# A change to a kernel

A Trainium2 kernel in raw Bass. Each change is traced through the code before it is run; then its result is given, and at the end why.

## The inputs

From the reference program:

~~~python
kernel_name = 'mk_vit_tower_postln_d1_tok_img256_r4_991035'
~~~

The reference program's inputs, by name, type and shape:

~~~text
x: float32 [16, 3, 128, 128]
L0_tok_conv_w: float32 [64, 3, 16, 16]
L0_tok_conv_b: float32 [64]
L0_tok_ln_w: float32 [64]
L0_tok_ln_b: float32 [64]
L0_tok_qkv_w: float32 [192, 64]
L0_tok_qkv_b: float32 [192]
L0_tok_proj_w: float32 [64, 64]
L0_tok_proj_b: float32 [64]
L0_tok_ff_w1: float32 [256, 64]
L0_tok_ff_b1: float32 [256]
L0_tok_ff_w2: float32 [64, 256]
L0_tok_ff_b2: float32 [64]
L0_attn_Wq: float32 [64, 64]
L0_attn_bq: float32 [64]
L0_attn_Wk: float32 [64, 64]
L0_attn_bk: float32 [64]
L0_attn_Wv: float32 [64, 64]
L0_attn_bv: float32 [64]
L0_attn_beta: float32 [2]
L0_ffn_ln1_w: float32 [64]
L0_ffn_ln2_w: float32 [64]
L0_ffn_wq: float32 [64, 64]
L0_ffn_wk: float32 [32, 64]
L0_ffn_wv: float32 [32, 64]
L0_ffn_wo: float32 [64, 64]
L0_ffn_router_w: float32 [8, 64]
L0_ffn_w1: float32 [8, 170, 64]
L0_ffn_w2: float32 [8, 64, 170]
L0_ffn_w3: float32 [8, 170, 64]
~~~

## The kernel

This version passes the check below. Parts that the changes do not touch are left out, as marked.

~~~python
from contextlib import ExitStack
import concourse.bass as bass
from concourse import mybir
ALU = mybir.AluOpType
ACT = mybir.ActivationFunctionType
AX = mybir.AxisListType.X
F32 = mybir.dt.float32
F32R = mybir.dt.float32r
BF16 = mybir.dt.bfloat16
P = 128
B, C, IMG, PATCH = 16, 3, 128, 16
GRID = IMG // PATCH
N = GRID * GRID
D = 64
HALF = 64
COLS = B * N * D // P
HC = COLS // 2
KCH = C * PATCH * PATCH // P
W8 = B // 2
HEADS, HD = 8, 8
FF = 256
FH, FHD, FKV = 4, 16, 2
NE, HID = 8, 170
REST = HID - P
PER = P // REST
RESTS = [list(range(e, min(e + PER, NE))) for e in range(0, NE, PER)]
CH = NE + len(RESTS)
DOWN = NE * D + NE * D
EPS = 1e-5
EPS_RMS = 1e-6
PACK_A = dict(ident=P, conv=KCH * D, conv_b=D, pos=N, ln_w=1, ln_b=1)
PACK_B = dict(ff1=FF, ff1_b=2, ff2=2 * D, ff2_b=1, wq=P, wk=P, wv=P, proj=P, bq=1, bk=1, bv=1, bp=1,
              head_mask=HEADS)
PACK_C = dict(aq=P, ak=P, av=P, abq=1, abk=1, abv=D, beta=2, cosines=2 * N,
              fq=P, fq_turned=P, fk=P, fk_turned=P, fv=2 * FKV * FHD, fo=P, router=NE, rope_cos=N, rope_sin=N,
              causal=FH * N, fhead_mask=FH, rank=NE, ln1=1, ln2=1)
PACK_D = dict(up=2 * CH * P)
PACK_E = dict(down=DOWN)
def width(pack):
    return sum(pack.values())
def columns(pack, name):
    at = 0
    for key, n in pack.items():
        if key == name:
            return slice(at, at + n)
        at += n
    raise KeyError(name)
def build(nc, x, pack_a, pack_b, pack_c, pack_d, pack_e, out):
    with ExitStack() as ctx:
        def sb(name, shape, dt=F32):
            return ctx.enter_context(nc.sbuf_tensor(name, shape, dt))
        made = {}
        def sem(name):
            if name not in made:
                made[name] = ctx.enter_context(nc.semaphore(name))
            return made[name]
        PS = ctx.enter_context(nc.psum_tensor("PS", [P, 8, 512], F32))
        A = sb("pack_a_sb", [P, width(PACK_A)])
        Bp = sb("pack_b_sb", [P, width(PACK_B)])
        Cp = sb("pack_c_sb", [P, width(PACK_C)])
        up_w = sb("up_w", [P, 2 * CH * P])
        up_hi = sb("up_hi", [P, 2 * CH * P], F32R)
        up_lo = sb("up_lo", [P, 2 * CH * P], F32R)
        down_w = sb("down_w", [P, DOWN])
        def a(name):
            return A[:, columns(PACK_A, name)]
        def b(name):
            return Bp[:, columns(PACK_B, name)]
        def c(name):
            return Cp[:, columns(PACK_C, name)]
        shared_x = sb("shared_x", [P, KCH * 1024])
        shared_p = sb("shared_p", [P, 4 * COLS])
        shared_f = sb("shared_f", [P, 4 * COLS])
        VO1 = 2 * W8 * 4 * P
        shared_h = sb("shared_h", [P, max(VO1 + W8 * HEADS * N, CH * 2 * COLS)])
        x_sb = shared_x[:, :].rearrange("q (k c) -> q k c", k=KCH)
        patches = shared_p[:, :].rearrange("q (k c) -> q k c", k=2)
        x_patches = shared_f[:, :].rearrange("q (k c) -> q k c", k=2)
# ... lines 79 to 93 left out
        h2 = sb("h2", [P, COLS])
        h3 = sb("h3", [P, COLS])
        q_diag = sb("q_diag", [P, W8, 2, N])
        kf = sb("kf", [P, COLS])
        vo = shared_h[:, 0:VO1].rearrange("q (p t c d) -> q p t c d", p=2, t=W8, c=4)
        k_heads = shared_h[:, VO1:VO1 + W8 * HEADS * N].rearrange("q (w h n) -> q w h n", w=W8, h=HEADS)
        top = sb("top", [P, 2, HEADS])
        shifted = sb("shifted", [P, 2, COLS])
        probs = sb("probs", [P, 2, COLS])
        recip = sb("recip", [HALF, 2, COLS])
        attended = sb("attended", [P, COLS])
        bias = sb("bias", [P, N])
        q2_diag = sb("q2_diag", [P, W8, 2, N])
        k2 = sb("k2", [P, COLS])
        v2 = sb("v2", [P, W8, D + 1])
        s2 = sb("s2", [P, COLS])
        s2_top = sb("s2_top", [P, W8])
        s2_shift = sb("s2_shift", [P, COLS])
        p2 = sb("p2", [P, 4, P])
        r2 = sb("r2", [P, W8])
# ... lines 114 to 118 left out
        rope = shared_f[:, :].rearrange("q (k c) -> q k c", k=4)
        kr = sb("kr", [P, COLS])
        q3_diag = sb("q3_diag", [P, W8, 2, N])
        VO3 = 2 * W8 * FKV * P
        vo3 = shared_x[:, 0:VO3].rearrange("q (p t c d) -> q p t c d", p=2, t=W8, c=FKV)
        k3_heads = shared_x[:, VO3:VO3 + W8 * FH * N].rearrange("q (w h n) -> q w h n", w=W8, h=FH)
        causal_bf = sb("causal_bf", [P, FH * N], BF16)
        ident_bf = sb("ident_bf", [P, P], BF16)
        attended3 = attended
# ... lines 128 to 131 left out
        xf = sb("xf", [P, 2, COLS], F32R)
        router_s = sb("router_s", [P, NE])
        router_hi = sb("router_hi", [P, NE], F32R)
        router_lo = sb("router_lo", [P, NE], F32R)
        gate = shared_p[:, 0:2 * COLS].rearrange("q (k c) -> q k c", k=2)
        hh = shared_h[:, 0:CH * 2 * COLS].rearrange("q (c s t) -> q c s t", c=CH, s=2)
        small = {k: sb("r_" + k, [P, 8, NE]) for k in
                 ("shift", "exp", "prob", "same1", "rank1", "one1", "prob2", "same2", "rank2", "one2",
# ... lines 140 to 142 left out
        weighted = shared_p[:, 2 * COLS:].rearrange("q (k e d) -> q k e d", k=2, e=NE)
# ... lines 144 to 146 left out
        def tiles(t):
            return t[:, :].rearrange("q (t d) -> q t d", d=D)
        def half(t, g):
            return t[:, g * HC:(g + 1) * HC]
        def diagonal(t, h2, p, g, chunks, step, wide, ones):
            row = t.shape[1]
            per = chunks * P
            return bass.AP(t, (HALF * h2) * row + p * W8 * per + g * 4 * per + h2 * wide + ones * D,
                           [[row, HALF], [per, 4], [step, chunks], [1, wide]])
        def vo_part(h2, p, g, ones=0):
            return diagonal(shared_h, h2, p, g, 4, P + 2 * HD, HD, ones)
        def vo3_part(h2, p, g, ones=0):
            return diagonal(shared_x, h2, p, g, FKV, P + 2 * FHD, FHD, ones)
        block = ctx.enter_context(nc.Block())
        @block.sync
        def _(sp):
            def load_x(k):
                ch, ph = k // 2, k % 2
                rows = x[:, ch].rearrange("b (i r) w -> b i (r w)", i=GRID)[:, :, ph * 1024:(ph + 1) * 1024]
                sp.dma_start(x_sb[:, k, :], rows).then_inc(sem(f"x_loaded{k}"), 16)
            sp.dma_start(A[:, :], pack_a).then_inc(sem("pack_a_loaded"), 16)
            for k in range(KCH):
                load_x(k)
            sp.dma_start(Bp[:, :], pack_b).then_inc(sem("pack_b_loaded"), 16)
            sp.dma_start(up_w[:, :], pack_d).then_inc(sem("up_w_loaded"), 16)
            sp.dma_start(Cp[:, :], pack_c).then_inc(sem("pack_c_loaded"), 16)
            sp.dma_start(down_w[:, :], pack_e).then_inc(sem("down_w_loaded"), 16)
            for s in range(2):
                sp.wait_ge(sem("out_normed"), s + 1)
                dst = out.rearrange("(s u p) n d -> s u (p n) d", s=2, p=2)[s].rearrange("u q d -> q u d")
                sp.dma_start(dst, out_sb[:, s]).then_inc(sem("stored"), 16)
            sp.wait_ge(sem("stored"), 32)
        @block.tensor
        def _(pe):
# ... lines 181 to 198 left out
                m.then_inc(sem("conv_summed"), 1)
            def ffn(name, src, u_banks):
                for g in range(2):
                    pe.wait_ge(sem(name + "_in"), g + 1)
                    for m in range(2):
                        for s in range(2):
                            r = slice(HALF * s, HALF * s + HALF)
                            t = mm(PS[:, u_banks[g] + s, m * HC:(m + 1) * HC], b("ff1")[r, m * P:(m + 1) * P],
                                   src[r, g * HC:(g + 1) * HC], start=True, stop=True)
                    t.then_inc(sem(name + "_up"), 1)
                for g in range(2):
                    pe.wait_ge(sem(name + "_gelu"), 2 * g + 2)
                    for s in range(2):
                        r = slice(HALF * s, HALF * s + HALF)
                        for m in range(2):
                            t = mm(PS[r, 6 + g, 0:HC], b("ff2")[:, m * D:(m + 1) * D],
                                   hidden[:, m, s, g * HC:(g + 1) * HC], start=(m == 0), stop=(m == 1))
                    t.then_inc(sem(name + "_down"), 1)
            def values(src, w, wide, bank, g):
                for u in (2 * g, 2 * g + 1):
                    at = (u % 2) * 2 * wide
                    t = mm(PS[:, bank, at:at + 2 * wide], src[:, u * P:(u + 1) * P], w, start=True, stop=True)
                return t
# ... lines 222 to 244 left out
            def scores1(w):
                if w % 4 == 0:
                    pe.wait_ge(sem("q1_act"), w // 4 + 1)
                    pe.wait_ge(sem("q1_dve"), w // 4 + 1)
                    pe.wait_ge(sem("k1_act"), w // 4 + 1)
                    pe.wait_ge(sem("k1_dve"), w // 4 + 1)
                if w >= 2:
                    pe.wait_ge(sem("att1_shifted"), w - 1)
                mm(PS[:, 6 + w % 2, :], q_diag[:, w].rearrange("q s n -> q (s n)"),
                   k_heads[:, w].rearrange("q h n -> q (h n)"), start=True, stop=True).then_inc(sem("att1_scores"), 1)
            def turn1(w):
                pe.wait_ge(sem("att1_shifted"), w + 1)
                if w >= 2:
                    pe.wait_ge(sem("att1_probs"), w - 1)
                for ch in range(4):
                    t = tp(PS[:, w % 2, ch * P:(ch + 1) * P], shifted[:, w % 2, ch * P:(ch + 1) * P], ident)
                t.then_inc(sem("att1_turned"), 1)
            def mix1(w):
                if w % 4 == 0:
                    pe.wait_ge(sem("v1_act"), w // 4 + 1)
                    pe.wait_ge(sem("v1_dve"), w // 4 + 1)
                pe.wait_ge(sem("att1_probs"), w + 1)
                for s in range(2):
                    at = ((w % 4) * 2 + s) * D
                    for ch in range(4):
                        t = mm(PS[:, 4 + w // 4, at:at + D], vo[:, w % 2, (w // 2) * 2 + s, ch],
                               probs[:, w % 2, ch * P + s * HALF:ch * P + (s + 1) * HALF],
                               start=(ch == 0), stop=(ch == 3))
                t.then_inc(sem("att1_mixed"), 1)
            pe.wait_ge(sem("vo_made"), 1)
            for w in range(W8 + 2):
# ... lines 276 to 278 left out
                    turn1(w - 1)
                if w >= 2:
                    mix1(w - 2)
            def project1(g):
                pe.wait_ge(sem("att1_ready"), g + 1)
                mm(PS[:, 2 + g, 0:HC], b("proj"), half(attended, g),
                   start=True, stop=True).then_inc(sem("proj_mm"), 1)
            project1(0)
            project1(1)
            ffn("ffn2", h2, (0, 4))
            pe.wait_ge(sem("pack_c_loaded"), 16)
            for g in range(2):
                pe.wait_ge(sem("h3_ready"), g + 1)
                cols = slice(g * HC, (g + 1) * HC)
                mm(PS[:, 4 * g, 0:HC], c("aq"), h3[:, cols], start=True, stop=True).then_inc(sem("q2_mm"), 1)
                mm(PS[:, 4 * g + 1, 0:HC], c("ak"), h3[:, cols], start=True, stop=True).then_inc(sem("k2_mm"), 1)
                values(h3, c("av"), D, 4 * g + 2, g).then_inc(sem("v2_mm"), 1)
                for u in (2 * g, 2 * g + 1):
# ... lines 297 to 346 left out
            def turn3(i):
                pe.wait_ge(sem("att3_shifted"), i + 1)
                if i >= 2:
                    pe.wait_ge(sem("att3_probs"), i - 1)
                for n in range(4):
                    t = tp(PS[:, 2 + 4 * (i % 2), n * P:(n + 1) * P], shifted[:, i % 2, n * P:(n + 1) * P], ident)
                t.then_inc(sem("att3_turned"), 1)
            def mix3(i):
                if i % 2 == 0:
                    pe.wait_ge(sem("v3_ready"), i // 2 + 1)
                pe.wait_ge(sem("att3_probs"), i + 1)
                for w in (2 * i, 2 * i + 1):
                    for s in range(2):
                        at = ((w % 4) * 2 + s) * D
                        for ch in range(FKV):
                            n = (w % 2) * FKV + ch
                            t = mm(PS[:, 3 + 4 * (w // 4), at:at + D], vo3[:, w % 2, (w // 2) * 2 + s, ch],
                                   probs[:, i % 2, n * P + s * HALF:n * P + (s + 1) * HALF],
                                   start=(ch == 0), stop=(ch == FKV - 1))
                t.then_inc(sem("att3_mixed"), 1)
            pe.wait_ge(sem("causal_made"), 1)
            pe.wait_ge(sem("ident_bf_made"), 1)
# ... lines 369 to 372 left out
                    turn3(i)
                if i >= 1:
                    mix3(i - 1)
            for g in range(2):
                pe.wait_ge(sem("att3_ready"), g + 1)
                values(attended3, c("fo"), D, 4 * g, g).then_inc(sem("fo_mm"), 1)
            for g in range(2):
                pe.wait_ge(sem("parts_ready"), g + 1)
# ... lines 381 to 393 left out
            for s in range(2):
                for ch in range(CH):
                    n = s * CH + ch
                    if n >= 2:
                        pe.wait_ge(sem("hh_ready"), n - 1)
                    for v in range(2):
                        at = (2 * ch + v) * P
                        mm(PS[:, 3 + 3 * (n % 2) + v, :], up_hi[:, at:at + P], xf[:, s, :], start=True, stop=False)
                        t = mm(PS[:, 3 + 3 * (n % 2) + v, :], up_lo[:, at:at + P], xf[:, s, :], start=False, stop=True)
                        t.then_inc(sem("up_mm"), 1)
            pe.wait_ge(sem("down_w_loaded"), 16)
            for n in range(8):
                s, u = n // 4, n % 4
                if n % 4 == 0:
                    pe.wait_ge(sem("hh_ready"), CH * (s + 1))
                if n == 3:
                    pe.wait_ge(sem("logits_read"), 1)
                if n >= 4:
                    pe.wait_ge(sem("tile_weighted"), n - 3)
                bank = (0, 1, 5, 2)[n % 4]
                tok = slice(u * P, (u + 1) * P)
                for ex in range(NE):
                    mm(PS[:, bank, ex * D:(ex + 1) * D], hh[:, ex, s, tok], down_w[:, ex * D:(ex + 1) * D],
                       start=(ex == 0), stop=False, skip_group_check=True)
                for r, experts in enumerate(RESTS):
                    cols = slice(experts[0] * D, (experts[-1] + 1) * D)
                    t = mm(PS[:, bank, cols], hh[:, NE + r, s, tok], down_w[:, NE * D + cols.start:NE * D + cols.stop],
                           start=False, stop=True, skip_group_check=True)
                t.then_inc(sem("down_mm"), 1)
        @block.scalar
        def _(act):
            f = nc.scalar.activation
            for k in range(KCH):
                act.wait_ge(sem("patches_turned"), 2 * k + 1)
                if k >= 2:
                    act.wait_ge(sem("conv_summed"), k - 1)
                f(patches[:, k % 2, 0:512], PS[:, 2 * (k % 2), :], ACT.Copy).then_inc(sem("patches_copied_act"), 1)
            def squares_of(name, src):
                for g in range(2):
                    act.wait_ge(sem(name + "_centred"), g + 1)
                    f(half(squares, g), half(src, g), ACT.Square).then_inc(sem(name + "_squared"), 1)
            def gelus(name, u_banks):
                for g in range(2):
                    act.wait_ge(sem(name + "_up"), g + 1)
                    for m in range(2):
                        f(hidden[:, m, :, g * HC:(g + 1) * HC],
                          PS[:, u_banks[g]:u_banks[g] + 2, m * HC:(m + 1) * HC],
                          ACT.Gelu_apprx_tanh, bias=b("ff1_b")[:, m:m + 1]).then_inc(sem(name + "_gelu"), 1)
# ... lines 442 to 448 left out
            for g in range(2):
# ... lines 450 to 459 left out
                if g == 0:
                    act.wait_ge(sem("vo_made"), 1)
                act.wait_ge(sem("v1_mm"), g + 1)
                src = PS[HALF:P, 4 + g, 0:HC].rearrange("q (t c e d) -> q t c e d", t=4, c=4, e=2)
                for h2_ in range(2):
# ... lines 465 to 467 left out
            for w in range(W8):
                act.wait_ge(sem("att1_turned"), w + 1)
                if w >= 2:
                    act.wait_ge(sem("att1_mixed"), w - 1)
                f(probs[:, w % 2, :], PS[:, w % 2, :], ACT.Exp, scale=scale1).then_inc(sem("att1_probs"), 1)
            gelus("ffn2", (0, 4))
            act.wait_ge(sem("pack_c_loaded"), 16)
            for g in range(2):
                ws = slice(4 * g, 4 * g + 4)
                cols = slice(g * HC, (g + 1) * HC)
                act.wait_ge(sem("q2_mm"), g + 1)
                for s in range(2):
                    r = slice(HALF * s, HALF * s + HALF)
# ... lines 481 to 483 left out
            for g in range(2):
                act.wait_ge(sem("att2_turned"), g + 1)
                f(p2[:, 2 * g:2 * g + 2, :], PS[:, 4 * g + 1, 0:HC].rearrange("q (u n) -> q u n", n=P),
                  ACT.Exp).then_inc(sem("att2_probs"), 1)
# ... lines 488 to 493 left out
            for g in range(2):
# ... lines 495 to 502 left out
                t.then_inc(sem("v3_ready"), 1)
                act.wait_ge(sem("kr_ready"), g + 1)
                for h in range(FH):
                    t = f(k3_heads[:, 4 * g:4 * g + 4, h, :], half(kr, g).rearrange("q (w n) -> q w n", n=N),
# ... lines 507 to 509 left out
            for i in range(4):
                act.wait_ge(sem("att3_turned"), i + 1)
                if i >= 2:
                    act.wait_ge(sem("att3_mixed"), i - 1)
                f(probs[:, i % 2, :], PS[:, 2 + 4 * (i % 2), :], ACT.Exp, scale=scale3).then_inc(sem("att3_probs"), 1)
            squares_of("rms2", h5)
            act.wait_ge(sem("parts_turned"), 1)
            f(xf[:, 0, :], PS[:, 1, :], ACT.Copy).then_inc(sem("xf_ready"), 1)
            act.wait_ge(sem("logits_read"), 1)
            f(small["exp"][:, :, :], small["shift"][:, :, :], ACT.Exp).then_inc(sem("router_exp"), 1)
            for n in range(2 * CH):
                act.wait_ge(sem("up_mm"), 2 * n + 1)
                if n >= 2:
                    act.wait_ge(sem("hh_ready"), n - 1)
                f(gate[:, n % 2, :], PS[:, 3 + 3 * (n % 2), :], ACT.Silu).then_inc(sem("gated"), 1)
            for s in range(2):
                act.wait_ge(sem("lnf_centred"), s + 1)
                f(half(squares, s), half(centred, s), ACT.Square).then_inc(sem("lnf_squared"), 1)
        @block.gpsimd
        def _(pool):
            g_ = nc.gpsimd
            g_.memset(minus_half[:, :], -0.5).then_inc(sem("minus_half_made"), 1)
            g_.memset(q_diag[:, :, :, :], 0.0)
            g_.memset(q2_diag[:, :, :, :], 0.0)
            g_.memset(q3_diag[:, :, :, :], 0.0)
            g_.memset(v2[:, :, D:D + 1], 1.0).then_inc(sem("zeros_made"), 1)
            g_.memset(vo[:, :, :, :, :], 0.0).then_inc(sem("vo_zero"), 1)
            for n in range(8):
                pool.wait_ge(sem("vo_zero"), n + 1)
                g_.memset(vo_part(n // 4, n // 2 % 2, n % 2, ones=1), 1.0).then_inc(sem("vo_zero"), 1)
            pool.wait_ge(sem("vo_zero"), 9)
            g_.memset(spare[:, 0:1], 0.0).then_inc(sem("vo_made"), 1)
            def powers(name):
                for g in range(2):
                    pool.wait_ge(sem(name + "_var"), g + 1)
                    g_.tensor_tensor(rstd[:, 4 * g:4 * g + 4], var[:, 4 * g:4 * g + 4],
                                     minus_half[:, 4 * g:4 * g + 4], ALU.pow).then_inc(sem(name + "_rstd"), 1)
            pool.wait_ge(sem("minus_half_made"), 1)
            powers("ln0")
            pool.wait_ge(sem("conv_summed"), KCH)
            g_.memset(vo3[:, :, :, :, :], 0.0).then_inc(sem("vo3_zero"), 1)
            for n in range(8):
                pool.wait_ge(sem("vo3_zero"), n + 1)
                g_.memset(vo3_part(n // 4, n // 2 % 2, n % 2, ones=1), 1.0).then_inc(sem("vo3_zero"), 1)
            pool.wait_ge(sem("vo3_zero"), 9)
            g_.memset(spare[:, 0:1], 0.0).then_inc(sem("vo3_made"), 1)
            pool.wait_ge(sem("pack_c_loaded"), 16)
            g_.tensor_scalar(router_s[:, :], c("router"), c("ln2"), None, ALU.mult).then_inc(sem("router_s"), 1)
            pool.wait_ge(sem("router_s"), 1)
            g_.tensor_copy(router_hi[:, :], router_s[:, :]).then_inc(sem("router_h"), 1)
            pool.wait_ge(sem("router_h"), 1)
            g_.tensor_tensor(router_lo[:, :], router_s[:, :], router_hi[:, :].bitcast(F32),
                             ALU.subtract).then_inc(sem("router_made"), 1)
            g_.tensor_copy(causal_bf[:, :], c("causal")).then_inc(sem("causal_made"), 1)
            g_.tensor_copy(ident_bf[:, :], a("ident")).then_inc(sem("ident_bf_made"), 1)
            pool.wait_ge(sem("up_w_loaded"), 16)
            g_.tensor_scalar(up_w[:, :], up_w[:, :], c("ln2"), None, ALU.mult).then_inc(sem("up_scaled"), 1)
            pool.wait_ge(sem("up_scaled"), 1)
            g_.tensor_copy(up_hi[:, :], up_w[:, :]).then_inc(sem("up_h"), 1)
            pool.wait_ge(sem("up_h"), 1)
            g_.tensor_tensor(up_lo[:, :], up_w[:, :], up_hi[:, :].bitcast(F32), ALU.subtract).then_inc(sem("up_split"), 1)
            powers("ln1")
            powers("rms1")
            for g in range(2):
                pool.wait_ge(sem("rope_q"), g + 1)
                for s in range(2):
                    r = slice(HALF * s, HALF * s + HALF)
                    cols = slice(g * HC, (g + 1) * HC)
                    if g or s:
                        pool.wait_ge(sem("q3_ready"), 2 * g + s)
                    g_.tensor_tensor(q3_diag[r, 4 * g:4 * g + 4, s, :],
                                     rope[r, 0, cols].rearrange("q (w n) -> q w n", n=N),
                                     rope[r, 1, cols].rearrange("q (w n) -> q w n", n=N), ALU.add)\
                        .then_inc(sem("q3_ready"), 1)
            pool.wait_ge(sem("q3_ready"), 4)
            powers("rms2")
            pool.wait_ge(sem("rms2_centred"), 2)
            g_.tensor_tensor(h45[:, :], h4[:, :], h5[:, :], ALU.add).then_inc(sem("h45_ready"), 1)
            powers("lnf")
        @block.vector
        def _(ve):
# ... lines 591 to 615 left out
            def group(k):
                ve.wait_ge(sem(f"x_loaded{k}"), 16)
                if k >= 2:
                    ve.wait_ge(sem("patches_turned"), 2 * k - 2)
                v.tensor_copy(x_patches[:, k % 2, :].rearrange("q (j r w) -> q j r w", j=GRID, r=8),
                              x_sb[:, k, :].rearrange("q (r j w) -> q j r w", r=8, j=GRID)).then_inc(sem("x_grouped"), 1)
# ... lines 622 to 627 left out
                    ve.wait_ge(sem("conv_summed"), k - 1)
# ... lines 629 to 631 left out
            ve.wait_ge(sem("conv_summed"), KCH)
# ... lines 633 to 650 left out
            for g in range(2):
# ... lines 652 to 669 left out
                t.then_inc(sem("v1_dve"), 1)
            def shift(name, bank, n):
                ve.wait_ge(sem(name + "_scores"), n + 1)
                if n >= 2:
                    ve.wait_ge(sem(name + "_turned"), n - 1)
                rows = PS[:, bank, :].rearrange("q (h n) -> q h n", n=N)
                v.reduce_max(top[:, n % 2, :], rows, AX).then_inc(sem(name + "_top"), 1)
                ve.wait_ge(sem(name + "_top"), n + 1)
                v.tensor_tensor(shifted[:, n % 2, :].rearrange("q (h n) -> q h n", n=N), rows,
                                top[:, n % 2, :].unsqueeze(2).to_broadcast([P, 8, N]), ALU.subtract)\
                    .then_inc(sem(name + "_shifted"), 1)
            def divide(name, bank, g, dst):
                ve.wait_ge(sem(name + "_mixed"), (4 if name == "att1" else 2) * (g + 1))
                v.reciprocal(recip[:, g, :], PS[HALF:P, bank, :]).then_inc(sem(name + "_recip"), 1)
                ve.wait_ge(sem(name + "_recip"), g + 1)
                for s in range(2):
                    t = v.tensor_tensor(dst[HALF * s:HALF * s + HALF, g * HC:(g + 1) * HC].rearrange("q (w n) -> q w n", n=N),
                                        PS[0:HALF, bank, :].rearrange("q (w s n) -> q w s n", s=2, n=N)[:, :, s],
                                        recip[:, g, :].rearrange("q (w s n) -> q w s n", s=2, n=N)[:, :, s], ALU.mult)
                t.then_inc(sem(name + "_ready"), 1)
            for w in range(W8):
                shift("att1", 6 + w % 2, w)
                if w == 6:
                    divide("att1", 4, 0, attended)
            divide("att1", 5, 1, attended)
            ve.wait_ge(sem("proj_bias_made"), 1)
            for g in range(2):
                ve.wait_ge(sem("proj_mm"), g + 1)
                v.scalar_tensor_tensor(out=half(h2, g), in0=PS[:, 2 + g, 0:HC], scalar=proj_bias[:, 0:1],
                                       in1=half(h0, g), op0=ALU.add, op1=ALU.add).then_inc(sem("ffn2_in"), 1)
            ve.wait_ge(sem("pack_c_loaded"), 16)
            v.tensor_scalar(bias[:, :], c("cosines")[:, N:2 * N], c("beta")[:, 1:2], None, ALU.mult).then_inc(sem("bias_part"), 1)
            ve.wait_ge(sem("bias_part"), 1)
            v.scalar_tensor_tensor(out=bias[:, :], in0=c("cosines")[:, 0:N], scalar=c("beta")[:, 0:1], in1=bias[:, :],
                                   op0=ALU.mult, op1=ALU.add).then_inc(sem("bias_made"), 1)
            for g in range(2):
                ve.wait_ge(sem("ffn2_down"), g + 1)
                v.scalar_tensor_tensor(out=half(h3, g), in0=PS[:, 6 + g, 0:HC], scalar=b("ff2_b"),
                                       in1=half(h2, g), op0=ALU.add, op1=ALU.add).then_inc(sem("h3_ready"), 1)
            for g in range(2):
                cols = slice(g * HC, (g + 1) * HC)
# ... lines 711 to 753 left out
            for g in range(2):
# ... lines 755 to 764 left out
                ve.wait_ge(sem("rope_k"), g + 1)
                v.tensor_tensor(half(kr, g), rope[:, 2, cols], rope[:, 3, cols], ALU.add).then_inc(sem("kr_ready"), 1)
            for i in range(4):
                shift("att3", (0, 4, 1, 5)[i], i)
            divide("att3", 3, 0, attended3)
            divide("att3", 7, 1, attended3)
            for g in range(2):
                ve.wait_ge(sem("fo_mm"), g + 1)
                v.tensor_tensor(half(h5, g), PS[:, 4 * g, 0:HC], half(h4, g), ALU.add).then_inc(sem("rms2_centred"), 1)
            normalise("rms2", h5, lambda g: tiles(h5n)[:, 4 * g:4 * g + 4], EPS_RMS)
            for g in range(2):
# ... lines 776 to 783 left out
            ve.wait_ge(sem("parts_turned"), 1)
            v.tensor_copy(xf[:, 1, :], PS[:, 5, :]).then_inc(sem("xf_ready"), 1)
            def spread(name):
                return few[name][:, :].unsqueeze(2).to_broadcast([P, 8, NE])
# ... lines 788 to 794 left out
            def top_of(dst, src):
                return lambda: v.reduce_max(few[dst][:, :], small[src][:, :, :], AX)
            def pair(dst, x0, x1, op):
                return lambda: v.tensor_tensor(small[dst][:, :, :], small[x0][:, :, :], x1, op)
            def few_pair(dst, x0, x1, op):
                return lambda: v.tensor_tensor(few[dst][:, :], few[x0][:, :], few[x1][:, :], op)
# ... lines 801 to 824 left out
            for n in range(2 * CH):
                s, ch = n // CH, n % CH
                ve.wait_ge(sem("gated"), n + 1)
                ve.wait_ge(sem("up_mm"), 2 * n + 2)
                v.tensor_tensor(hh[:, ch, s, :], PS[:, 4 + 3 * (n % 2), :], gate[:, n % 2, :], ALU.mult)\
                    .then_inc(sem("hh_ready"), 1)
                if n < len(router_steps):
                    if n == 0:
# ... lines 833 to 835 left out
                    router_steps[n]().then_inc(routed, 1)
            ve.wait_ge(routed, len(router_steps) + 1)
            for s in range(2):
                for u in range(4):
                    n = 4 * s + u
                    ve.wait_ge(sem("down_mm"), n + 1)
                    v.tensor_tensor(weighted[:, n % 2], PS[:, (0, 1, 5, 2)[n % 4], :].rearrange("q (e d) -> q e d", d=D),
                                    small["weights"][:, 2 * u + s, :].unsqueeze(2).to_broadcast([P, NE, D]), ALU.mult)\
                        .then_inc(sem("tile_weighted"), 1)
                    ve.wait_ge(sem("tile_weighted"), n + 1)
# ... lines 846 to 865 left out
def layouts(np, t):
    def w(name):
        return np.asarray(t[name])
    def both(m):
        return np.concatenate([m, m], axis=0)
    def diag(m):
        n = m.shape[1]
        z = np.zeros((P, 2 * n), np.float32)
        z[:D, :n] = m
        z[D:, n:] = m
        return z
    def col(vec):
        return both(vec.reshape(D, 1))
    def row(vec):
        return np.broadcast_to(vec.reshape(1, -1), (P, vec.size))
    def pack(names, parts):
        assert {k: v.shape[1] for k, v in parts.items()} == names, \
            {k: v.shape for k, v in parts.items() if v.shape[1] != names.get(k)}
        return np.ascontiguousarray(np.concatenate([parts[k] for k in names], axis=1))
# ... lines 885 to 890 left out
        ident=np.eye(P, dtype=np.float32), conv=conv, conv_b=row(w("L0_tok_conv_b")), pos=both(pe.T),
# ... lines 892 to 913 left out
    pack_c = pack(PACK_C, dict(
# ... lines 915 to 920 left out
        rope_cos=both(np.tile(cos, (FH, 1))), rope_sin=both(np.tile(sign * sin, (FH, 1))),
        causal=both(np.tile(causal, (1, FH))),
        fhead_mask=(feature // FHD == np.arange(FH)[None, :]).astype(np.float32),
        rank=row(np.arange(NE, 0, -1).astype(np.float32)), ln1=col(w("L0_ffn_ln1_w")), ln2=col(w("L0_ffn_ln2_w"))))
    up = np.zeros((CH, 2, P, D), np.float32)
    down = np.zeros((P, DOWN), np.float32)
    w2 = w("L0_ffn_w2").transpose(0, 2, 1)
    for v, name in enumerate(("L0_ffn_w1", "L0_ffn_w3")):
        up[:NE, v] = w(name)[:, :P]
        for r, experts in enumerate(RESTS):
            for n, ex in enumerate(experts):
                up[NE + r, v, n * REST:(n + 1) * REST] = w(name)[ex, P:]
    for ex in range(NE):
        down[:, ex * D:(ex + 1) * D] = w2[ex, :P]
        n = ex % PER
        down[n * REST:(n + 1) * REST, (NE + ex) * D:(NE + ex + 1) * D] = w2[ex, P:]
    pack_d = np.ascontiguousarray(both(up.reshape(2 * CH * P, D).T))
    return dict(x=np.ascontiguousarray(w("x")), pack_a=pack_a, pack_b=pack_b, pack_c=pack_c, pack_d=pack_d, pack_e=down)
def kernel(**inputs):
    import numpy as np
    import concourse.bacc as bacc
    from concourse.bass_utils import run_bass_kernel_spmd
    nc = bacc.Bacc("TRN2", target_bir_lowering=False, num_devices=1)
    arrays, args = {}, []
    for name, arr in layouts(np, inputs).items():
        arrays[name + "_dram"] = arr
        args.append(nc.dram_tensor(name + "_dram", arr.shape, mybir.dt.from_np(arr.dtype), kind="ExternalInput").ap())
    args.append(nc.dram_tensor("out_dram", (B, N, D), F32, kind="ExternalOutput").ap())
    build(nc, *args)
    r = run_bass_kernel_spmd(nc, [arrays], core_ids=[0])
    return r.results[0]["out_dram"]
~~~

## The check

Each version is built for the chip and then run in the instruction-level simulator with its race detector on. The run must end, and the outputs must be finite and agree with the reference within bounds. A version can fail by a data race, a semaphore race, a deadlock, NaN or inf, wrong values, a read of memory that it has not written, or a refusal by the build. The simulator fills memory that was never written with NaN and refuses most reads of bytes that still belong to an earlier tile. The race detector takes semaphore waits and drains, with what follows from them, as order. Queue order serves between TensorE's matmuls and transposes, except in the row-tile case below; on another engine it does not order a compute instruction's write after an earlier compute instruction's read, whatever the distance. It also counts as data races, when nothing orders them, two engines on one PSUM bank and 32-partition quadrant, reads included; two matmuls from different row tiles of one tiling mode into one bank and quadrant; and two Pool instructions in which different Q7 cores both read or both write the same 16 partitions, the cores being counted from each operand's start partition. A wait on an engine's compute instruction covers its earlier compute instructions. Most reads of SBUF or PSUM bytes last written under another tensor's name are refused, padding included.

## Change 1, to the kernel above

~~~diff
--- before.py
+++ after.py
@@ -21,11 +21,11 @@
 FF = 256
 FH, FHD, FKV = 4, 16, 2
 NE, HID = 8, 170
-REST = HID - P
-PER = P // REST
-RESTS = [list(range(e, min(e + PER, NE))) for e in range(0, NE, PER)]
-CH = NE + len(RESTS)
-DOWN = NE * D + NE * D
+CH = -(-NE * HID // P)
+UPBUF = 3
+def experts_of(chunk):
+    return range(chunk * P // HID, min((chunk * P + P - 1) // HID, NE - 1) + 1)
+DOWN_AT = [D * sum(len(experts_of(ch)) for ch in range(n)) for n in range(CH + 1)]
 EPS = 1e-5
 EPS_RMS = 1e-6
 PACK_A = dict(ident=P, conv=KCH * D, conv_b=D, pos=N, ln_w=1, ln_b=1)
@@ -35,7 +35,7 @@
               fq=P, fq_turned=P, fk=P, fk_turned=P, fv=2 * FKV * FHD, fo=P, router=NE, rope_cos=N, rope_sin=N,
               causal=FH * N, fhead_mask=FH, rank=NE, ln1=1, ln2=1)
 PACK_D = dict(up=2 * CH * P)
-PACK_E = dict(down=DOWN)
+PACK_E = dict(down=DOWN_AT[CH])
 def width(pack):
     return sum(pack.values())
 def columns(pack, name):
@@ -61,7 +61,7 @@
         up_w = sb("up_w", [P, 2 * CH * P])
         up_hi = sb("up_hi", [P, 2 * CH * P], F32R)
         up_lo = sb("up_lo", [P, 2 * CH * P], F32R)
-        down_w = sb("down_w", [P, DOWN])
+        down_w = sb("down_w", [P, DOWN_AT[CH]])
         def a(name):
             return A[:, columns(PACK_A, name)]
         def b(name):
@@ -71,8 +71,7 @@
         shared_x = sb("shared_x", [P, KCH * 1024])
         shared_p = sb("shared_p", [P, 4 * COLS])
         shared_f = sb("shared_f", [P, 4 * COLS])
-        VO1 = 2 * W8 * 4 * P
-        shared_h = sb("shared_h", [P, max(VO1 + W8 * HEADS * N, CH * 2 * COLS)])
+        shared_h = sb("shared_h", [P, CH * 2 * COLS])
         x_sb = shared_x[:, :].rearrange("q (k c) -> q k c", k=KCH)
         patches = shared_p[:, :].rearrange("q (k c) -> q k c", k=2)
         x_patches = shared_f[:, :].rearrange("q (k c) -> q k c", k=2)
@@ -95,18 +94,19 @@
         h3 = sb("h3", [P, COLS])
         q_diag = sb("q_diag", [P, W8, 2, N])
         kf = sb("kf", [P, COLS])
-        vo = shared_h[:, 0:VO1].rearrange("q (p t c d) -> q p t c d", p=2, t=W8, c=4)
-        k_heads = shared_h[:, VO1:VO1 + W8 * HEADS * N].rearrange("q (w h n) -> q w h n", w=W8, h=HEADS)
+        k_heads = shared_h[:, 0:W8 * HEADS * N].rearrange("q (w h n) -> q w h n", w=W8, h=HEADS)
+        vo = sb("vo", [P, 2, W8, 4, 2, HD + 1])
+        r1 = sb("r1", [P, W8, HEADS])
         top = sb("top", [P, 2, HEADS])
         shifted = sb("shifted", [P, 2, COLS])
         probs = sb("probs", [P, 2, COLS])
-        recip = sb("recip", [HALF, 2, COLS])
         attended = sb("attended", [P, COLS])
         bias = sb("bias", [P, N])
         q2_diag = sb("q2_diag", [P, W8, 2, N])
         k2 = sb("k2", [P, COLS])
         v2 = sb("v2", [P, W8, D + 1])
         s2 = sb("s2", [P, COLS])
+        on = s2[:, :].rearrange("q (w d) -> q w d", d=D)
         s2_top = sb("s2_top", [P, W8])
         s2_shift = sb("s2_shift", [P, COLS])
         p2 = sb("p2", [P, 4, P])
@@ -119,9 +119,8 @@
         rope = shared_f[:, :].rearrange("q (k c) -> q k c", k=4)
         kr = sb("kr", [P, COLS])
         q3_diag = sb("q3_diag", [P, W8, 2, N])
-        VO3 = 2 * W8 * FKV * P
-        vo3 = shared_x[:, 0:VO3].rearrange("q (p t c d) -> q p t c d", p=2, t=W8, c=FKV)
-        k3_heads = shared_x[:, VO3:VO3 + W8 * FH * N].rearrange("q (w h n) -> q w h n", w=W8, h=FH)
+        vo3 = sb("vo3", [P, 2, W8, FKV, 2, FHD + 1])
+        k3_heads = shared_x[:, 0:W8 * FH * N].rearrange("q (w h n) -> q w h n", w=W8, h=FH)
         causal_bf = sb("causal_bf", [P, FH * N], BF16)
         ident_bf = sb("ident_bf", [P, P], BF16)
         attended3 = attended
@@ -133,7 +132,7 @@
         router_s = sb("router_s", [P, NE])
         router_hi = sb("router_hi", [P, NE], F32R)
         router_lo = sb("router_lo", [P, NE], F32R)
-        gate = shared_p[:, 0:2 * COLS].rearrange("q (k c) -> q k c", k=2)
+        gate = shared_f[:, 0:UPBUF * COLS].rearrange("q (k c) -> q k c", k=UPBUF)
         hh = shared_h[:, 0:CH * 2 * COLS].rearrange("q (c s t) -> q c s t", c=CH, s=2)
         small = {k: sb("r_" + k, [P, 8, NE]) for k in
                  ("shift", "exp", "prob", "same1", "rank1", "one1", "prob2", "same2", "rank2", "one2",
@@ -148,15 +147,12 @@
             return t[:, :].rearrange("q (t d) -> q t d", d=D)
         def half(t, g):
             return t[:, g * HC:(g + 1) * HC]
-        def diagonal(t, h2, p, g, chunks, step, wide, ones):
-            row = t.shape[1]
-            per = chunks * P
-            return bass.AP(t, (HALF * h2) * row + p * W8 * per + g * 4 * per + h2 * wide + ones * D,
-                           [[row, HALF], [per, 4], [step, chunks], [1, wide]])
-        def vo_part(h2, p, g, ones=0):
-            return diagonal(shared_h, h2, p, g, 4, P + 2 * HD, HD, ones)
-        def vo3_part(h2, p, g, ones=0):
-            return diagonal(shared_x, h2, p, g, FKV, P + 2 * FHD, FHD, ones)
+        def vo_part(h2, p, g):
+            return vo[HALF * h2:HALF * h2 + HALF, p, 4 * g:4 * g + 4, :, h2, 0:HD]
+        def vo3_part(h2, p, g):
+            return vo3[HALF * h2:HALF * h2 + HALF, p, 4 * g:4 * g + 4, :, h2, 0:FHD]
+        UP_BANKS = (3, 6, 0)
+        DOWN_BANKS = (5, 2, 3, 4)
         block = ctx.enter_context(nc.Block())
         @block.sync
         def _(sp):
@@ -264,12 +260,13 @@
                     pe.wait_ge(sem("v1_act"), w // 4 + 1)
                     pe.wait_ge(sem("v1_dve"), w // 4 + 1)
                 pe.wait_ge(sem("att1_probs"), w + 1)
+                wide = 2 * (HD + 1)
                 for s in range(2):
-                    at = ((w % 4) * 2 + s) * D
+                    r = slice(HALF * s, HALF * s + HALF)
                     for ch in range(4):
-                        t = mm(PS[:, 4 + w // 4, at:at + D], vo[:, w % 2, (w // 2) * 2 + s, ch],
-                               probs[:, w % 2, ch * P + s * HALF:ch * P + (s + 1) * HALF],
-                               start=(ch == 0), stop=(ch == 3))
+                        at = ((w % 4) * 4 + ch) * wide
+                        t = mm(PS[r, 4 + w // 4, at:at + wide], probs[:, w % 2, ch * P + s * HALF:ch * P + (s + 1) * HALF],
+                               vo[:, w % 2, (w // 2) * 2 + s, ch].rearrange("q e d -> q (e d)"), start=True, stop=True)
                 t.then_inc(sem("att1_mixed"), 1)
             pe.wait_ge(sem("vo_made"), 1)
             for w in range(W8 + 2):
@@ -279,12 +276,21 @@
                     turn1(w - 1)
                 if w >= 2:
                     mix1(w - 2)
+            def mixed_to_features(name, bank, g):
+                pe.wait_ge(sem(name + "_divided"), g + 1)
+                for w in range(4 * g, 4 * g + 4):
+                    for s in range(2):
+                        r = slice(HALF * s, HALF * s + HALF)
+                        t = mm(PS[r, bank, (w % 4) * N:(w % 4 + 1) * N], on[r, w, :], ident[r, r], start=True, stop=True)
+                t.then_inc(sem(name + "_back"), 1)
             def project1(g):
                 pe.wait_ge(sem("att1_ready"), g + 1)
                 mm(PS[:, 2 + g, 0:HC], b("proj"), half(attended, g),
                    start=True, stop=True).then_inc(sem("proj_mm"), 1)
-            project1(0)
-            project1(1)
+            for g in range(2):
+                mixed_to_features("att1", g, g)
+            for g in range(2):
+                project1(g)
             ffn("ffn2", h2, (0, 4))
             pe.wait_ge(sem("pack_c_loaded"), 16)
             for g in range(2):
@@ -355,14 +361,16 @@
                 if i % 2 == 0:
                     pe.wait_ge(sem("v3_ready"), i // 2 + 1)
                 pe.wait_ge(sem("att3_probs"), i + 1)
+                wide = 2 * (FHD + 1)
                 for w in (2 * i, 2 * i + 1):
                     for s in range(2):
-                        at = ((w % 4) * 2 + s) * D
+                        r = slice(HALF * s, HALF * s + HALF)
                         for ch in range(FKV):
                             n = (w % 2) * FKV + ch
-                            t = mm(PS[:, 3 + 4 * (w // 4), at:at + D], vo3[:, w % 2, (w // 2) * 2 + s, ch],
+                            at = ((w % 4) * FKV + ch) * wide
+                            t = mm(PS[r, 3 + 4 * (w // 4), at:at + wide],
                                    probs[:, i % 2, n * P + s * HALF:n * P + (s + 1) * HALF],
-                                   start=(ch == 0), stop=(ch == FKV - 1))
+                                   vo3[:, w % 2, (w // 2) * 2 + s, ch].rearrange("q e d -> q (e d)"), start=True, stop=True)
                 t.then_inc(sem("att3_mixed"), 1)
             pe.wait_ge(sem("causal_made"), 1)
             pe.wait_ge(sem("ident_bf_made"), 1)
@@ -373,6 +381,8 @@
                     turn3(i)
                 if i >= 1:
                     mix3(i - 1)
+            for g in range(2):
+                mixed_to_features("att3", 2 + 4 * g, g)
             for g in range(2):
                 pe.wait_ge(sem("att3_ready"), g + 1)
                 values(attended3, c("fo"), D, 4 * g, g).then_inc(sem("fo_mm"), 1)
@@ -394,31 +404,31 @@
             for s in range(2):
                 for ch in range(CH):
                     n = s * CH + ch
-                    if n >= 2:
-                        pe.wait_ge(sem("hh_ready"), n - 1)
+                    if n >= UPBUF:
+                        pe.wait_ge(sem("hh_ready"), n - UPBUF + 1)
                     for v in range(2):
                         at = (2 * ch + v) * P
-                        mm(PS[:, 3 + 3 * (n % 2) + v, :], up_hi[:, at:at + P], xf[:, s, :], start=True, stop=False)
-                        t = mm(PS[:, 3 + 3 * (n % 2) + v, :], up_lo[:, at:at + P], xf[:, s, :], start=False, stop=True)
+                        mm(PS[:, UP_BANKS[n % UPBUF] + v, :], up_hi[:, at:at + P], xf[:, s, :], start=True, stop=False)
+                        t = mm(PS[:, UP_BANKS[n % UPBUF] + v, :], up_lo[:, at:at + P], xf[:, s, :], start=False, stop=True)
                         t.then_inc(sem("up_mm"), 1)
             pe.wait_ge(sem("down_w_loaded"), 16)
             for n in range(8):
                 s, u = n // 4, n % 4
                 if n % 4 == 0:
                     pe.wait_ge(sem("hh_ready"), CH * (s + 1))
-                if n == 3:
+                if n == 1:
                     pe.wait_ge(sem("logits_read"), 1)
+                if n == 2:
+                    pe.wait_ge(sem("hh_ready"), 2 * CH)
                 if n >= 4:
                     pe.wait_ge(sem("tile_weighted"), n - 3)
-                bank = (0, 1, 5, 2)[n % 4]
+                bank = DOWN_BANKS[n % 4]
                 tok = slice(u * P, (u + 1) * P)
-                for ex in range(NE):
-                    mm(PS[:, bank, ex * D:(ex + 1) * D], hh[:, ex, s, tok], down_w[:, ex * D:(ex + 1) * D],
-                       start=(ex == 0), stop=False, skip_group_check=True)
-                for r, experts in enumerate(RESTS):
-                    cols = slice(experts[0] * D, (experts[-1] + 1) * D)
-                    t = mm(PS[:, bank, cols], hh[:, NE + r, s, tok], down_w[:, NE * D + cols.start:NE * D + cols.stop],
-                           start=False, stop=True, skip_group_check=True)
+                for ch in range(CH):
+                    ex = experts_of(ch)
+                    t = mm(PS[:, bank, ex[0] * D:(ex[-1] + 1) * D], hh[:, ch, s, tok],
+                           down_w[:, DOWN_AT[ch]:DOWN_AT[ch + 1]],
+                           start=(ch == 0), stop=(ch == CH - 1), skip_group_check=True)
                 t.then_inc(sem("down_mm"), 1)
         @block.scalar
         def _(act):
@@ -470,6 +480,9 @@
                 if w >= 2:
                     act.wait_ge(sem("att1_mixed"), w - 1)
                 f(probs[:, w % 2, :], PS[:, w % 2, :], ACT.Exp, scale=scale1).then_inc(sem("att1_probs"), 1)
+            for g in range(2):
+                act.wait_ge(sem("att1_back"), g + 1)
+                f(half(attended, g), PS[:, g, 0:HC], ACT.Copy).then_inc(sem("att1_ready"), 1)
             gelus("ffn2", (0, 4))
             act.wait_ge(sem("pack_c_loaded"), 16)
             for g in range(2):
@@ -512,6 +525,9 @@
                 if i >= 2:
                     act.wait_ge(sem("att3_mixed"), i - 1)
                 f(probs[:, i % 2, :], PS[:, 2 + 4 * (i % 2), :], ACT.Exp, scale=scale3).then_inc(sem("att3_probs"), 1)
+            for g in range(2):
+                act.wait_ge(sem("att3_back"), g + 1)
+                f(half(attended3, g), PS[:, 2 + 4 * g, 0:HC], ACT.Copy).then_inc(sem("att3_ready"), 1)
             squares_of("rms2", h5)
             act.wait_ge(sem("parts_turned"), 1)
             f(xf[:, 0, :], PS[:, 1, :], ACT.Copy).then_inc(sem("xf_ready"), 1)
@@ -519,9 +535,9 @@
             f(small["exp"][:, :, :], small["shift"][:, :, :], ACT.Exp).then_inc(sem("router_exp"), 1)
             for n in range(2 * CH):
                 act.wait_ge(sem("up_mm"), 2 * n + 1)
-                if n >= 2:
-                    act.wait_ge(sem("hh_ready"), n - 1)
-                f(gate[:, n % 2, :], PS[:, 3 + 3 * (n % 2), :], ACT.Silu).then_inc(sem("gated"), 1)
+                if n >= UPBUF:
+                    act.wait_ge(sem("hh_ready"), n - UPBUF + 1)
+                f(gate[:, n % UPBUF, :], PS[:, UP_BANKS[n % UPBUF], :], ACT.Silu).then_inc(sem("gated"), 1)
             for s in range(2):
                 act.wait_ge(sem("lnf_centred"), s + 1)
                 f(half(squares, s), half(centred, s), ACT.Square).then_inc(sem("lnf_squared"), 1)
@@ -533,11 +549,11 @@
             g_.memset(q2_diag[:, :, :, :], 0.0)
             g_.memset(q3_diag[:, :, :, :], 0.0)
             g_.memset(v2[:, :, D:D + 1], 1.0).then_inc(sem("zeros_made"), 1)
-            g_.memset(vo[:, :, :, :, :], 0.0).then_inc(sem("vo_zero"), 1)
-            for n in range(8):
-                pool.wait_ge(sem("vo_zero"), n + 1)
-                g_.memset(vo_part(n // 4, n // 2 % 2, n % 2, ones=1), 1.0).then_inc(sem("vo_zero"), 1)
-            pool.wait_ge(sem("vo_zero"), 9)
+            g_.memset(vo[:, :, :, :, :, :], 0.0).then_inc(sem("vo_zero"), 1)
+            for h2_ in range(2):
+                pool.wait_ge(sem("vo_zero"), h2_ + 1)
+                g_.memset(vo[HALF * h2_:HALF * h2_ + HALF, :, :, :, h2_, HD:HD + 1], 1.0).then_inc(sem("vo_zero"), 1)
+            pool.wait_ge(sem("vo_zero"), 3)
             g_.memset(spare[:, 0:1], 0.0).then_inc(sem("vo_made"), 1)
             def powers(name):
                 for g in range(2):
@@ -546,12 +562,11 @@
                                      minus_half[:, 4 * g:4 * g + 4], ALU.pow).then_inc(sem(name + "_rstd"), 1)
             pool.wait_ge(sem("minus_half_made"), 1)
             powers("ln0")
-            pool.wait_ge(sem("conv_summed"), KCH)
-            g_.memset(vo3[:, :, :, :, :], 0.0).then_inc(sem("vo3_zero"), 1)
-            for n in range(8):
-                pool.wait_ge(sem("vo3_zero"), n + 1)
-                g_.memset(vo3_part(n // 4, n // 2 % 2, n % 2, ones=1), 1.0).then_inc(sem("vo3_zero"), 1)
-            pool.wait_ge(sem("vo3_zero"), 9)
+            g_.memset(vo3[:, :, :, :, :, :], 0.0).then_inc(sem("vo3_zero"), 1)
+            for h2_ in range(2):
+                pool.wait_ge(sem("vo3_zero"), h2_ + 1)
+                g_.memset(vo3[HALF * h2_:HALF * h2_ + HALF, :, :, :, h2_, FHD:FHD + 1], 1.0).then_inc(sem("vo3_zero"), 1)
+            pool.wait_ge(sem("vo3_zero"), 3)
             g_.memset(spare[:, 0:1], 0.0).then_inc(sem("vo3_made"), 1)
             pool.wait_ge(sem("pack_c_loaded"), 16)
             g_.tensor_scalar(router_s[:, :], c("router"), c("ln2"), None, ALU.mult).then_inc(sem("router_s"), 1)
@@ -678,20 +693,20 @@
                 v.tensor_tensor(shifted[:, n % 2, :].rearrange("q (h n) -> q h n", n=N), rows,
                                 top[:, n % 2, :].unsqueeze(2).to_broadcast([P, 8, N]), ALU.subtract)\
                     .then_inc(sem(name + "_shifted"), 1)
-            def divide(name, bank, g, dst):
+            def divide(name, bank, g, heads, size):
                 ve.wait_ge(sem(name + "_mixed"), (4 if name == "att1" else 2) * (g + 1))
-                v.reciprocal(recip[:, g, :], PS[HALF:P, bank, :]).then_inc(sem(name + "_recip"), 1)
+                mix = PS[:, bank, 0:4 * heads * (size + 1)].rearrange("q (w h d) -> q w h d", w=4, h=heads)
+                rec = r1[:, 4 * g:4 * g + 4, 0:heads]
+                v.reciprocal(rec, mix[:, :, :, size]).then_inc(sem(name + "_recip"), 1)
                 ve.wait_ge(sem(name + "_recip"), g + 1)
-                for s in range(2):
-                    t = v.tensor_tensor(dst[HALF * s:HALF * s + HALF, g * HC:(g + 1) * HC].rearrange("q (w n) -> q w n", n=N),
-                                        PS[0:HALF, bank, :].rearrange("q (w s n) -> q w s n", s=2, n=N)[:, :, s],
-                                        recip[:, g, :].rearrange("q (w s n) -> q w s n", s=2, n=N)[:, :, s], ALU.mult)
-                t.then_inc(sem(name + "_ready"), 1)
+                v.tensor_tensor(on[:, 4 * g:4 * g + 4, :].rearrange("q w (h d) -> q w h d", h=heads), mix[:, :, :, 0:size],
+                                rec.unsqueeze(3).to_broadcast([P, 4, heads, size]), ALU.mult)\
+                    .then_inc(sem(name + "_divided"), 1)
             for w in range(W8):
                 shift("att1", 6 + w % 2, w)
                 if w == 6:
-                    divide("att1", 4, 0, attended)
-            divide("att1", 5, 1, attended)
+                    divide("att1", 4, 0, HEADS, HD)
+            divide("att1", 5, 1, HEADS, HD)
             ve.wait_ge(sem("proj_bias_made"), 1)
             for g in range(2):
                 ve.wait_ge(sem("proj_mm"), g + 1)
@@ -766,8 +781,8 @@
                 v.tensor_tensor(half(kr, g), rope[:, 2, cols], rope[:, 3, cols], ALU.add).then_inc(sem("kr_ready"), 1)
             for i in range(4):
                 shift("att3", (0, 4, 1, 5)[i], i)
-            divide("att3", 3, 0, attended3)
-            divide("att3", 7, 1, attended3)
+            divide("att3", 3, 0, FH, FHD)
+            divide("att3", 7, 1, FH, FHD)
             for g in range(2):
                 ve.wait_ge(sem("fo_mm"), g + 1)
                 v.tensor_tensor(half(h5, g), PS[:, 4 * g, 0:HC], half(h4, g), ALU.add).then_inc(sem("rms2_centred"), 1)
@@ -826,7 +841,7 @@
                 s, ch = n // CH, n % CH
                 ve.wait_ge(sem("gated"), n + 1)
                 ve.wait_ge(sem("up_mm"), 2 * n + 2)
-                v.tensor_tensor(hh[:, ch, s, :], PS[:, 4 + 3 * (n % 2), :], gate[:, n % 2, :], ALU.mult)\
+                v.tensor_tensor(hh[:, ch, s, :], PS[:, UP_BANKS[n % UPBUF] + 1, :], gate[:, n % UPBUF, :], ALU.mult)\
                     .then_inc(sem("hh_ready"), 1)
                 if n < len(router_steps):
                     if n == 0:
@@ -839,7 +854,7 @@
                 for u in range(4):
                     n = 4 * s + u
                     ve.wait_ge(sem("down_mm"), n + 1)
-                    v.tensor_tensor(weighted[:, n % 2], PS[:, (0, 1, 5, 2)[n % 4], :].rearrange("q (e d) -> q e d", d=D),
+                    v.tensor_tensor(weighted[:, n % 2], PS[:, DOWN_BANKS[n % 4], :].rearrange("q (e d) -> q e d", d=D),
                                     small["weights"][:, 2 * u + s, :].unsqueeze(2).to_broadcast([P, NE, D]), ALU.mult)\
                         .then_inc(sem("tile_weighted"), 1)
                     ve.wait_ge(sem("tile_weighted"), n + 1)
@@ -922,18 +937,16 @@
         causal=both(np.tile(causal, (1, FH))),
         fhead_mask=(feature // FHD == np.arange(FH)[None, :]).astype(np.float32),
         rank=row(np.arange(NE, 0, -1).astype(np.float32)), ln1=col(w("L0_ffn_ln1_w")), ln2=col(w("L0_ffn_ln2_w"))))
-    up = np.zeros((CH, 2, P, D), np.float32)
-    down = np.zeros((P, DOWN), np.float32)
+    up = np.zeros((2, CH * P, D), np.float32)
+    down = np.zeros((P, DOWN_AT[CH]), np.float32)
     w2 = w("L0_ffn_w2").transpose(0, 2, 1)
     for v, name in enumerate(("L0_ffn_w1", "L0_ffn_w3")):
-        up[:NE, v] = w(name)[:, :P]
-        for r, experts in enumerate(RESTS):
-            for n, ex in enumerate(experts):
-                up[NE + r, v, n * REST:(n + 1) * REST] = w(name)[ex, P:]
-    for ex in range(NE):
-        down[:, ex * D:(ex + 1) * D] = w2[ex, :P]
-        n = ex % PER
-        down[n * REST:(n + 1) * REST, (NE + ex) * D:(NE + ex + 1) * D] = w2[ex, P:]
+        up[v, :NE * HID] = w(name).reshape(NE * HID, D)
+    up = up.reshape(2, CH, P, D).transpose(1, 0, 2, 3)
+    for ch in range(CH):
+        for n, ex in enumerate(experts_of(ch)):
+            r0, r1 = max(ch * P, ex * HID), min((ch + 1) * P, (ex + 1) * HID)
+            down[r0 - ch * P:r1 - ch * P, DOWN_AT[ch] + n * D:DOWN_AT[ch] + (n + 1) * D] = w2[ex, r0 - ex * HID:r1 - ex * HID]
     pack_d = np.ascontiguousarray(both(up.reshape(2 * CH * P, D).T))
     return dict(x=np.ascontiguousarray(w("x")), pack_a=pack_a, pack_b=pack_b, pack_c=pack_c, pack_d=pack_d, pack_e=down)
 def kernel(**inputs):
~~~

### Trace

1. Diff, in order.
 - Constants: `CH` by ceiling, `UPBUF = 3`, `experts_of`, `DOWN_AT`; `down_w` and `PACK_E` resized.
 - `shared_h` shrinks to `CH * 2 * COLS`; `k_heads` moves to its start; `vo`, `vo3`, `r1` become tensors; `recip` goes; `on` views `s2`.
 - `k3_heads` moves to the start of `shared_x`; `gate` moves from `shared_p` to `shared_f`, three slots.
 - `vo_part`, `vo3_part` are plain slices; `UP_BANKS`, `DOWN_BANKS` are new.
 - `mix1`, `mix3` swap operands; `mixed_to_features` writes banks 0, 1 and 2, 6.
 - Up loop uses three bank pairs; down loop uses 11 chunks and banks 5, 2, 3, 4.
 - ACT gains copies into `attended`; Pool memsets change and lose `conv_summed`.
 - DVE `divide` writes `on`; weights are repacked.

2. Chunks. 8*170 = 1360, so `CH` = 11; the old value was 8 + 3 = 11. `experts_of` gives {0},{0,1},{1,2},{2,3},{3},{3,4},{4,5},{5,6},{6},{6,7},{7}: 18 entries, so `DOWN_AT[11]` = 1152. Chunk 7 spans rows 896 to 1023; row 1020 starts expert 6. The last chunk has rows 1280 to 1407; those from 1360 are zero in `up` and `down`, so `hh` is 0 there.

3. Space. Columns change by -1024 (`shared_h`), +1152 (`vo`), +64 (`r1`), -1024 (`recip`), +1088 (`vo3`), +128 (`down_w`): +384, or 1536 bytes per partition. The growth is small and the total cannot be formed.

4. `mix1` values. After the transpose, `probs` chunk `ch` has rows (e, key) and columns (s, query). `probs` is now stationary with M = 64, and `vo[...]` is moving with 18 columns. Output `PS[r, 4 + w // 4, at:at + 18]`, `at` = 0 first, 15*18 = 270 last, ending at 288. Each matmul is its own `start=True` group, so clearing another's written bits loses no sum. `divide` reads `0:4 * 8 * 9` = 288 as (w, h, d), with h = 2ch + e, so every read column was written. For `mix3`, 34 columns, last `at` 7*34 = 238, end 272 = 4*4*17. K is 128 on both halves, hence one row tile.

5. Who fills `vo`? Pool zeroes it, then sets column `HD` to 1 for partitions 0:64 with e = 0 and 64:128 with e = 1. `vo_part` has shape [64, 4, 4, 8], as the old `diagonal` gave, so the writers' shape is kept. The writers for the values are partly left out; PE waits `vo_made`, `v1_act`, `v1_dve`. `vo3_part` gives [64, 4, 2, 16], likewise the old shape.

6. Could the Pool memsets clash between Q7 cores? The second ones-memset starts at partition 64, so core 0 serves 64-79, which core 4 zeroed. `wait_ge(sem("vo_zero"), h2_ + 1)` waits 1, then 2; the spare memset waits 3. Increments total 3. `vo3` follows the same counts. The ones patterns step 18 or 34 evenly over (p, t, c), so they are regular.

7. Does removing Pool's `conv_summed` wait expose something? It protected `x_sb` from the `vo3` memset in `shared_x`; `vo3` is now separate. `k3_heads` still overlays `x_sb`, but ACT writes it after `wait_ge(sem("kr_ready"), g + 1)`, far behind DVE's last read of x. The write covers all four heads for both halves. Closed.

8. `divide`. `reciprocal` reads the strided denominators from PSUM into `r1`; the multiply waits `_recip` g + 1. It has one PSUM input, and three free dims (4, heads, size). The denominators include exp(0) = 1 from the subtracted maximum. `on` overlays `s2`: att2 writes `s2` only after `h3`, ffn2, `proj_mm` and so after PE read `on`; att3 writes it again after the whole att2 and att3 chain. It is the same tensor name.

9. `mixed_to_features`, att1. lhsT `on[r, w, :]`, rhs `ident[r, r]`, output `PS[r, bank, ...]`: a 64 by 64 transpose. Do s = 0 and s = 1 break the row-tile rule? Row tile 0 goes to quadrants 0, 1 and row tile 64 to quadrants 2, 3; the Trainium skill's page on PSUM makes a conflict a matter of bank and quadrant. Different quadrants, so no clash.
   Does ACT still read banks 0 and 1 for Exp? PE reaches this code only after `mix1(7)`, which waits `att1_probs` 8. That closes it.

10. ACT copies. `att1_back` is waited for 1, then 2; each copy reads bank g, and `att1_ready` counts 1, 2. Layout: partitions (s, feature), columns (w, n), width 256, matching `half(attended, g)`. ffn2 then writes banks 0, 1 and 4, 5: `project1(1)` has waited `att1_ready` 2, and `att1_divided` 2 precedes it, so both ACT and DVE reads are finished. Row tiles of ffn2 against those of step 9 are separated by the same waits.

11. att3. Banks 2 and 6 were last read by Exp; `mix3(3)` waits `att3_probs` 4 before the new writes. `att3_ready` releases the `fo` matmuls into 0 and 4, whose `shift` reads precede `att3_divided` on DVE. `attended3` is rewritten by ACT long after `project1` read it, through the semaphore chain.

12. Up loop. n = 0 uses 3, 4; n = 1 uses 6, 7; n = 2 uses 0, 1 without an `hh_ready` wait. Is any earlier reader of 0, 1 open? DVE's `fo` read of bank 0 precedes the parts, and ACT reads bank 1 into `xf[:, 0]`, which these matmuls consume; PE's `xf` wait itself is left out. n = 3 waits `hh_ready` 1, n = 21 waits 19: slot n - 3 is consumed. ACT's wait is identical, so `gate[:, n % 3]` is free too; `hh` n - 3 itself waited `gated` n - 2.

13. `gate` in `shared_f`. The `rope` readers are Pool (`q3_ready` 4) and DVE (`kr_ready`), both before att3 scores; no visible reader remains when gating begins. `weighted` keeps the upper half of `shared_p`. Other views of `shared_f` in the left-out declarations cannot be told.

14. Down loop. n = 0, bank 5, waits `hh_ready` 11; n = 1, bank 2, waits `logits_read`, the guard the old code put on bank 2. n = 2 waits `hh_ready` 22 before banks 3 and 4, and n = 4 on waits `tile_weighted` 1 for bank 5. Last, n = 7 waits 4 for bank 4. `hh_ready` 22 does not depend on down results, so no cycle.
   Accumulation: chunk 0 has `start=True` on columns 0:64, and the Trainium skill's page on PSUM says this clears written bits of the whole bank in those quadrants. Chunk 1 then adds in 0:64 and overwrites 64:128; chunk 10 adds in 448:512. Is `stop=True` only on the last columns harmful? That page gives `last_mm` no effect, and `skip_group_check=True` is passed.

15. Host packing. `up` reshaped to (2, 11, 128, 64) and transposed gives the old order. For chunk 1, expert 0 takes w2 rows 128:170 into `down` rows 0:42 and expert 1 rows 0:86 into 42:128. Consistent with `hh`.

16. Forecast: no fault found. The riskiest access is the row-tiled write of banks 0 and 1 in `mixed_to_features`, closed by `pe.wait_ge(sem("att1_probs"), w + 1)` at w = 7 and by the separate quadrants. Remaining doubt lies with left-out views of `shared_f` and the `xf` wait. A pass is expected.

Verdict before the run: it passes the check (chance of passing: 82 in 100).

### Result

The version passed the check.

## Why change 1 passed

A near version failed with a data race:

~~~text
PsumBankConflict: PSUM bank conflict (core 0): PE WRITE(PS) and the earlier Activation READ(PS) both use PSUM bank 3, partitions 0-31, and nothing orders them: the earlier instruction is Activation instruction #100 and engine PE is only synchronized with Activation instructions through #97.
Prior Instruction I-1055 : ACT Activation wait:S[hh_ready]>=19 out=[dt.float32@shared_f_set:[[2048, 128], [1, 512]]] in=[dt.float32@PS_set+1536:[[4096, 128], [1, 512]], 0, 1, 0] func=ActivationFunctionType.Silu  update:S[gated]++1
[cut]
~~~

From that version to this one:

~~~diff
--- before.py
+++ after.py
@@ -419,4 +419,6 @@
                 if n == 1:
                     pe.wait_ge(sem("logits_read"), 1)
+                if n == 2:
+                    pe.wait_ge(sem("hh_ready"), 2 * CH)
                 if n >= 4:
                     pe.wait_ge(sem("tile_weighted"), n - 3)
~~~

The easiest place to break is the third down matmul group. `DOWN_BANKS = (5, 2, 3, 4)` puts n = 2 on bank 3, a bank that `UP_BANKS = (3, 6, 0)` gives to the up loop. Up trip 21 (21 % 3 = 0) is its last user, and its Silu reads `PS[:, UP_BANKS[n % UPBUF], :]` there.

Without the added lines, PE at n = 2 has seen at most `hh_ready` 19, from up trip 21's own wait `n - UPBUF + 1`; the n = 0 wait asks only for 11. The 19th `hh_ready` follows `gated` 19, so it covers Silu 18 and no later one. The near run's message fits: Activation #100 waits `S[hh_ready]>=19`, which is trip 21, reads PS+1536 (bank 3 at 512 columns each), and PE is synchronized only through #97, three Silus earlier.

`pe.wait_ge(sem("hh_ready"), 2 * CH)` asks for 22. DVE's 22nd increment waits `gated` 22, so Silu 21 is finished; DVE's own read of bank 4 is too, before n = 3 writes there. Banks 5 and 2 are outside the up loop, so n = 0 and 1 need no such wait.

The deciding rule, two engines on one bank and quadrant must be ordered, comes from the message; the Trainium skill's page on PSUM agrees.

On a chip. No chip run of this version is shown, and a pass in the simulator leaves that open.

The trace in hindsight. The forecast was right. Step 14 decided it: "n = 2 waits `hh_ready` 22 before banks 3 and 4" is the line whose absence made the near version fail, though the step did not name the Silu read it guards. Step 12's count, "n = 21 waits 19", matches the message's wait. Step 16 ranked `mixed_to_features` as riskiest; the near run shows the bank 3 hand-over broke instead when one wait was missing.

The recount holds: 18 entries, 1152 columns, +384 columns, 288 and 272 mixed columns, Pool count 3. 

Steps 5, 8, 12 and 13 leaned on left-out lines. The pass settles, for the checker, the doubt over other views of `shared_f` and PE's `xf` wait.

To carry over. When a change moves a later phase onto PSUM banks that a multi-buffered loop still uses, find the last trip that reads each bank and check that the new writer waits for that trip's count, not the count the loop's own reuse wait gives.
